# Long-convolution mixing block with layer norms and a 64-expert MoE layer

A Trainium2 kernel in raw Bass, and a series of changes to it. Each change is traced through the code, then its result is given.

The kernel runs in three phases over 4096 token rows of 512 features. For each of 32 tiles of 128 rows, the scalar engine normalises the rows, the tensor engine transposes and convolves them, the vector engine forms the residual `x1`, and the second norm `xn` goes to `xn_rows` and through `router`, whose logits mark six experts per token. The second phase reloads each tile, runs the shared expert with weights split into a high and a low part, and builds a list of up to 128 rows per expert. The third phase takes the 64 experts in turn: the pool engine gathers rows into `xg`, the tensor engine multiplies them by weights streamed through `ring`, and the scaled result is added to `out` by an accumulating DMA. All engines have their own streams, and counting semaphores order the hand-overs of SBUF slots and PSUM banks.

## The inputs

The reference program's inputs, by name, type and shape:

~~~text
x: float32 [16, 256, 512]
fside_S2_0: float32 [256]
ctx_2048: float32 [16, 256, 512]
L0_xattn_k: float32 [32, 512]
L0_ffn_gate_w: float32 [64, 512]
L0_ffn_gate_up_proj: float32 [64, 512, 384]
L0_ffn_down_proj: float32 [64, 192, 512]
L0_ffn_shared_gate_w: float32 [384, 512]
L0_ffn_shared_up_w: float32 [384, 512]
L0_ffn_shared_down_w: float32 [512, 384]
~~~

## The kernel

This version passes the check below. Parts that the changes do not touch are left out, as marked.

~~~python
from contextlib import ExitStack
import numpy as np
import concourse.bass as bass
from concourse import mybir
F32 = mybir.dt.float32
F32R = mybir.dt.float32r
BF16 = mybir.dt.bfloat16
I32 = mybir.dt.int32
U32 = mybir.dt.uint32
ALU = mybir.AluOpType
ACT = mybir.ActivationFunctionType
AX = mybir.AxisListType
P = 128
B, D, L = 16, 256, 512
NH = 8
NT = D // NH
T = B * D
NC = L // P
E, K, CAP = 64, 6, 128
I = 192
SI = 2 * I
IH = I // 2
KVC = B * NH * NH
NF = CAP // 8
MOVE_AT = NF + 2
LIST_AT = NT - 3
EPS = 1e-5
FLOOR = -87.3
OTHER, MARK = 1.0, 2.0
LP = L + E
NW = 4
NG = 8
NY = 4
def build(nc, x, skip, ctx_in, k, gate_w, gate_up, down, sh_gate, sh_up, sh_down,
          c_sq, c_order, c_slot, out):
    xn_rows = nc.dram_tensor("xn_rows", [T + CAP, LP], F32, kind="Internal").ap()
    x1_rows = nc.dram_tensor("x1_rows", [T, L], F32, kind="Internal").ap()
    filters = nc.dram_tensor("filters", [NT, 3, L + P], F32, kind="Internal").ap()
    with ExitStack() as stack:
        def sb(name, shape, dt=F32):
            return stack.enter_context(nc.sbuf_tensor(name, shape, dt))
        def ps(name, banks=1):
            return stack.enter_context(nc.psum_tensor(name, [P, banks * 512], F32))
        def sem(name):
            return stack.enter_context(nc.semaphore(name))
# ... lines 46 to 103 left out
        YY = [ps(f"Y{n}", 2) for n in range(2)]
        Y = [YY[n // 2][:, n % 2 * 512:(n % 2 + 1) * 512] for n in range(4)]
        TA, TB, OT, DX = ps("TA"), ps("TB"), ps("OT"), ps("DX")
        DN = [OT, DX]
# ... lines 108 to 116 left out
        skip_ready = sem("skip_ready")
        b_xT_lo, b_hT_lo, sh_lo = sem("b_xT_lo"), sem("b_hT_lo"), sem("sh_lo")
        v_ready, w_ready = sem("v_ready"), sem("w_ready")
        vT_ps, cT_ps, dx_ps, vT_sb, cT_sb = sem("vT_ps"), sem("cT_ps"), sem("dx_ps"), sem("vT_sb"), sem("cT_sb")
        kv_ready, conv_done, z_done, o_done = sem("kv_ready"), sem("conv_done"), sem("z_done"), sem("o_done")
        dc_ready, xr_ready, oT_ps, x1_ready = sem("dc_ready"), sem("xr_ready"), sem("oT_ps"), sem("x1_ready")
        ln2_stats, ln2_mv, ln2_sd, ln2_rstd = sem("ln2_stats"), sem("ln2_mv"), sem("ln2_sd"), sem("ln2_rstd")
        xn_ready, xT_ps, xT_sb, logit_ps = sem("xn_ready"), sem("xT_ps"), sem("xT_sb"), sem("logit_ps")
        x1_out, xn_out = [sem("x1_out0"), sem("x1_out1")], [sem("xn_out0"), sem("xn_out1")]
        max_ready, sc_ready, s8_ready = sem("max_ready"), sem("sc_ready"), sem("s8_ready")
# ... lines 127 to 129 left out
        prob_ready, prob_out, order_in = sem("prob_ready"), sem("prob_out"), sem("order_in")
        place_ps, place_sb, first_ready, first_cut = sem("place_ps"), sem("place_sb"), sem("first_ready"), sem("first_cut")
        half_in, chosen_ready, chosen_cut, chosen_ps = sem("half_in"), sem("chosen_ready"), sem("chosen_cut"), sem("chosen_ps")
        pad_ready, tok_ready = sem("pad_ready"), sem("tok_ready")
        b_xn_in, b_x1_in = [sem("b_xn_in0"), sem("b_xn_in1")], [sem("b_x1_in0"), sem("b_x1_in1")]
        b_xT_ps, b_xT_sb, gate_ps, up_ps = sem("b_xT_ps"), sem("b_xT_sb"), sem("gate_ps"), sem("up_ps")
        b_silu, b_hid, b_hT_ps, b_hT_sb, b_down = sem("b_silu"), sem("b_hid"), sem("b_hT_ps"), sem("b_hT_sb"), sem("b_down")
        y_ready, y_out = sem("y_ready"), [sem("y_out0"), sem("y_out1")]
        idx_ready = sem("idx_ready")
        weights_in = [sem(f"weights_in{r}") for r in range(NW)]
        gathered = [sem(f"gathered{r}") for r in range(NG)]
        c_xT_ps, c_xT_sb, c_gu, c_silu = sem("c_xT_ps"), sem("c_xT_sb"), sem("c_gu"), sem("c_silu")
        c_hid, c_hT_ps, c_hT_sb, c_down = sem("c_hid"), sem("c_hT_ps"), sem("c_hT_sb"), sem("c_down")
        c_hT_lo, c_d_high, c_d_low = sem("c_hT_lo"), sem("c_d_high"), sem("c_d_low")
        eo_ready, added = sem("eo_ready"), sem("added")
        def rows(dram, h):
            return dram.rearrange("(b h i) l -> h b i l", b=B, i=NH)[h]
        def landed(n, s, each):
            return (n - s) * (each // 2) + each
        def among(n, *numbers):
            return isinstance(n, int) and n in numbers
        x_f = x.rearrange("b d l -> (b d) l")
        c_f = ctx_in.rearrange("b d l -> (b d) l")
        skip_v = skip.rearrange("(h i) -> h i", i=NH)
        n_up = SI // P
        def weights(sp, e, r):
            sp.dma_start(ring[:, r, 0:NC * SI].rearrange("p (c n) -> p c n", c=NC),
                         gate_up[e].rearrange("(c p) n -> p c n", p=P)).then_inc(weights_in[r], 16)
            sp.dma_start(ring[0:IH, r, NC * SI:].rearrange("p (c n) -> p c n", c=2),
                         down[e].rearrange("(c p) n -> p c n", p=IH)).then_inc(weights_in[r], 16)
        turn_bank = [TB, DX, TB, TB, Y[0], Y[1], TB, Y[2], Y[3], TB, Y[3]]
        n_turn = 2 * NC + n_up
        def shared_part(n):
            if n < 2 * NC:
                c, g = n // 2, n % 2
                return sh_gu[:, :, c, g * SI:(g + 1) * SI], turn_bank[n][:, 0:SI]
            return sh_d[:, :, n - 2 * NC, :], turn_bank[n][:, :]
        block = stack.enter_context(nc.Block())
        @block.sync
        def _(sp):
            def load_rows(h, s):
                sp.dma_start(xt[:, s, :], rows(x_f, h)).then_inc(tile_in[s], 16)
                sp.dma_start(ct[:, s, :], rows(c_f, h)).then_inc(tile_in[s], 16)
            def load_filter(h):
                parts, whole = filters[h, 0, 0:L], filters[h, 2, L - P:L]
                sp.dma_start(gr[:], bass.AP(parts.tensor, parts.offset, [[1, P], [L + P, 2], [1, L]])).then_inc(filter_in, 16)
                sp.dma_start(gr0[:], bass.AP(whole.tensor, whole.offset, [[1, P], [1, P]])).then_inc(filter_in, 16)
            def load_skip(h, s):
                row = skip_v[h]
                sp.dma_start(skip_c[:, s, :], bass.AP(row.tensor, row.offset, [[0, B], [1, NH], [1, 1]])).then_inc(skip_in[s], 16)
            sp.dma_start(kin, k).then_inc(k_in, 16)
            load_rows(0, 0)
            sp.dma_start(sq[:], c_sq).then_inc(consts_in, 16)
            sp.dma_start(gate_in[:], gate_w).then_inc(gate_w_in, 16)
            load_skip(0, 0)
            load_skip(1, 1)
# ... lines 186 to 196 left out
            sp.dma_start(out[T:T + CAP, :], zeros[:, 0:L]).then_inc(pads_out, 16)
            sp.dma_start(ring[:, 0, 0:n_up * L].rearrange("p (a l) -> p a l", a=n_up),
                         sh_gate.rearrange("(a p) l -> p a l", p=P)).then_inc(sh_gu_in, 16)
            sp.dma_start(ring[:, 1, 0:n_up * L].rearrange("p (a l) -> p a l", a=n_up),
                         sh_up.rearrange("(a p) l -> p a l", p=P)).then_inc(sh_gu_in, 16)
            sp.dma_start(ring[:, 2, 0:NC * SI].rearrange("p (a i) -> p a i", a=NC),
                         sh_down.rearrange("(a p) i -> p a i", p=P)).then_inc(sh_down_in, 16)
            def store(h, s):
                sp.wait_ge(x1_ready, h + 1)
                sp.dma_start(rows(x1_rows, h), x1[:, s, :]).then_inc(x1_out[s], 16)
                sp.wait_ge(xn_ready, h + 1)
                sp.dma_start(rows(xn_rows[0:T, 0:L], h), xn[:, s, :]).then_inc(xn_out[s], 16)
            def load_tile(h, s):
                sp.wait_ge(xr_ready, h - 1)
                load_rows(h, s)
                load_skip(h, s)
            def iteration(h, s):
                if not among(h, NT - 1):
                    sp.wait_ge(g_ready, h + 1)
                    load_filter(h + 1)
                if not among(h, NT - 3, NT - 2, NT - 1):
                    load_tile(h + 3, 1 - s)
                if not among(h, 0):
                    store(h - 1, 1 - s)
# ... lines 221 to 229 left out
            def b_load_xn(t, s):
                if among(t, 0, 1):
                    sp.wait_ge(xT_ps, NT - 1 + t)
                    sp.wait_ge(xn_out[s], NT // 2 * 16)
                else:
                    sp.wait_ge(b_xT_ps, t - 1)
                sp.dma_start(xn[:, s, :], rows(xn_rows[0:T, 0:L], t)).then_inc(b_xn_in[s], 16)
            def b_load_x1(t, s):
                sp.wait_ge(x1_out[s], landed(t, s, 16))
                sp.dma_start(xr[:, s, :], rows(x1_rows, t)).then_inc(b_x1_in[s], 16)
            def b_store(t, s):
                sp.wait_ge(y_ready, t + 1)
                sp.dma_start(rows(out[0:T, :], t), y[:, s, :]).then_inc(y_out[s], 16)
# ... lines 243 to 247 left out
            def b_iteration(t, s, fetch_xn=True, fetch_x1=True, expert=None):
                if fetch_xn:
                    b_load_xn(t + 2, s)
                if expert is not None:
                    weights(sp, expert, expert)
                if not among(t, 0):
                    b_store(t - 1, 1 - s)
                    if fetch_x1:
                        b_load_x1(t + 1, 1 - s)
            sp.wait_ge(z_done, NC * NT)
            sp.wait_ge(o_done, NC * NT)
            sp.dma_start(place, c_order).then_inc(order_in, 16)
            b_iteration(0, 0)
            b_iteration(1, 1)
# ... lines 262 to 272 left out
            b_iteration(MOVE_AT + 1, 1)
            sp.wait_ge(first_ready, NF)
            sp.dma_start(both[:, CAP:], firsts[E:2 * E, :]).then_inc(half_in, 16)
            with sp.Fori(MOVE_AT // 2 + 1, NT // 2 - 1) as i:
                b_iteration(i * 2, 0)
                b_iteration(i * 2 + 1, 1)
            b_iteration(NT - 2, 0, fetch_xn=False)
            b_iteration(NT - 1, 1, fetch_xn=False, fetch_x1=False)
            b_store(NT - 1, 1)
            with sp.Fori(0, E // NW - 1) as i:
                for r in range(NW):
                    sp.wait_ge(c_down, i * NW + r + 1)
                    weights(sp, i * NW + r + NW, r)
        @block.tensor
        def _(pe):
            pe.wait_ge(consts_in, 16)
            pe.wait_ge(gate_w_in, 16)
            for c in range(NC):
                last = pe.transpose(Y[0][:, c * E:(c + 1) * E], gate_in[:, c * P:(c + 1) * P], ident[0:E, 0:E])
            last.then_inc(w_ps, 1)
            def transposes(h, s):
                pe.wait_ge(v_ready, h + 1)
                for c in range(NC):
                    last = pe.transpose(TA[:, c * P:(c + 1) * P], v[:, s, c * P:(c + 1) * P], ident)
                last.then_inc(vT_ps, 1)
                for c in range(NC):
                    last = pe.transpose(TB[:, c * P:(c + 1) * P], ct[:, s, c * P:(c + 1) * P], ident)
                last.then_inc(cT_ps, 1)
                pe.wait_ge(w_ready, h + 1)
                pe.wait_ge(skip_ready, h + 1)
                pe.matmul(DX[:, :], skip_b[:, s, :], w[:, s, :], start=True, stop=True).then_inc(dx_ps, 1)
            def conv(h, s, c, half):
                u = h * NC + c
                if half == 0:
                    if c == 0:
                        pe.wait_ge(g_ready, h + 1)
                    if c < NC - 1:
# ... lines 310 to 325 left out
            def turn_o(h, s):
                pe.wait_ge(o_done, h * NC + NC)
                for c in range(NC):
                    last = pe.transpose(OT[:, c * P:(c + 1) * P], o[:, s, c, :], ident)
                last.then_inc(oT_ps, 1)
            def turn_xn(h, s):
                pe.wait_ge(xn_ready, h + 1)
                for c in range(NC):
                    last = pe.transpose(TA[:, c * P:(c + 1) * P], xn[:, s, c * P:(c + 1) * P], ident)
                last.then_inc(xT_ps, 1)
            def router(h, s):
                pe.wait_ge(xT_sb, h + 1)
                for c in range(NC):
                    last = pe.matmul(DX[:, 0:E], xT[:, s, c, :], gateT[:, c, :], start=(c == 0), stop=(c == NC - 1))
                last.then_inc(logit_ps, 1)
            def turn_weights(n):
                if n == 0:
                    pe.wait_ge(cT_sb, NT)
                elif n == 1:
                    pe.wait_ge(sc_ready, NT - 2)
                    pe.wait_ge(xr_ready, NT)
                elif n in (4, 5):
                    pe.wait_ge(z_done, NC * NT - 1)
                elif n in (7, 8):
                    pe.wait_ge(z_done, NC * NT)
                else:
                    before = max(m for m in range(n) if turn_bank[m] is turn_bank[n])
                    pe.wait_ge(sh_lo, before + 1)
                if n < 2 * NC:
                    c, g = n // 2, n % 2
                    pe.wait_ge(sh_gu_in, 32)
                    for a in range(n_up):
                        last = pe.transpose(turn_bank[n][:, a * P:(a + 1) * P],
                                            ring[:, g, a * L + c * P:a * L + (c + 1) * P], ident)
                else:
                    a = n - 2 * NC
                    pe.wait_ge(sh_down_in, 16)
                    for c in range(NC):
                        last = pe.transpose(turn_bank[n][:, c * P:(c + 1) * P],
                                            ring[:, 2, c * SI + a * P:c * SI + (a + 1) * P], ident)
                last.then_inc(w_ps, 1)
            def iteration(h, s):
                conv(h, s, 0, 0)
                conv(h, s, 0, 1)
                if not among(h, NT - 1):
                    pe.wait_ge(vT_sb, h + 1)
                    pe.wait_ge(cT_sb, h + 1)
                    if not among(h, 0, 1):
                        pe.wait_ge(xT_sb, h - 1)
                        pe.wait_ge(sc_ready, h - 1)
                    transposes(h + 1, 1 - s)
                else:
# ... lines 378 to 408 left out
                iteration(i * 2 + 4, 0)
            for h in range(NT - 3, NT):
                iteration(h, h % 2)
            def places(g):
                if g == 0:
                    pe.wait_ge(mask_ready, NT)
                    pe.wait_ge(dve_setup, 4)
                    pe.wait_ge(x1_ready, NT)
                    pe.wait_ge(sc_ready, NT)
                elif g >= 2:
                    pe.wait_ge(place_sb, g - 1)
                for n in range(4):
                    m = g * 4 + n
                    last = pe.matmul(DN[g % 2][:, n * P:(n + 1) * P], mask[:, 2 * m:2 * m + 2, :], ident16[:],
                                     start=True, stop=True)
                last.then_inc(place_ps, 1)
            def turn_chosen():
                pe.wait_ge(chosen_ready, NF)
                pe.wait_ge(b_hT_lo, LIST_AT - 1)
                pe.transpose(TB[:, SI:SI + E], chosen, ident[0:E, 0:E]).then_inc(chosen_ps, 1)
            def b_turn(t, s):
                pe.wait_ge(b_xn_in[s], landed(t, s, 16))
                for c in range(NC):
                    last = pe.transpose(TA[:, c * P:(c + 1) * P], xn[:, s, c * P:(c + 1) * P], ident)
                last.then_inc(b_xT_ps, 1)
            def b_half(t, s, g):
                for c in range(NC):
                    for a, b in ((0, 0), (0, 1), (1, 0)):
                        last = pe.matmul(Y[2 * s + g][:, 0:SI], xTs[:, s, a, c, :], sh_gu[:, b, c, g * SI:(g + 1) * SI],
                                         start=(c + a + b == 0), stop=(c == NC - 1 and a == 1))
                last.then_inc(up_ps if g else gate_ps, 1)
            def b_turn_hid(t, s):
                pe.wait_ge(b_hid, t + 1)
                if not among(t, 0):
                    pe.wait_ge(b_hT_lo, t)
                if among(t, LIST_AT):
                    pe.wait_ge(tok_ready, 1)
                for a in range(n_up):
                    last = pe.transpose(TB[:, a * P:(a + 1) * P], hid[:, s, a * P:(a + 1) * P], ident)
                last.then_inc(b_hT_ps, 1)
            def b_out(t, s):
                pe.wait_ge(b_hT_lo, t + 1)
                for c in range(n_up):
                    for a, b in ((0, 0), (0, 1), (1, 0)):
                        last = pe.matmul(DN[s][:, :], hTs[:, s, a, c, :], sh_d[:, b, c, :],
                                         start=(c + a + b == 0), stop=(c == n_up - 1 and a == 1))
                last.then_inc(b_down, 1)
            def b_iteration(t, s, last=False):
                pe.wait_ge(b_xT_lo, t + 1)
                if not last:
                    b_turn(t + 1, 1 - s)
                pe.wait_ge(b_hid, t - 1)
                b_half(t, s, 0)
                if among(t, LIST_AT):
                    turn_chosen()
                b_turn_hid(t - 1, 1 - s)
# ... lines 465 to 504 left out
                b_iteration(t, t % 2, last=(t == NT - 1))
            b_turn_hid(NT - 1, 1)
            pe.wait_ge(y_ready, NT - 2)
            b_out(NT - 1, 1)
            def c_turn(e, s, g):
                pe.wait_ge(gathered[g], (e - g) * (16 // NG) + 16)
                for c in range(NC):
                    last = pe.transpose(TA[:, c * P:(c + 1) * P], xg[g][:, c * P:(c + 1) * P], ident)
                last.then_inc(c_xT_ps, 1)
            def c_up(e, s, r, part):
                for c in range(2 * part, 2 * part + 2):
                    last = pe.matmul(Y[s][:, 0:SI], xT[:, s, c, :], ring[:, r, c * SI:(c + 1) * SI],
                                     start=(c == 0), stop=(c == NC - 1))
                if part:
                    last.then_inc(c_gu, 1)
            def c_turn_hid(e, s):
                pe.wait_ge(c_hid, e + 1)
                for a in range(2):
                    last = pe.transpose(TB[0:IH, a * P:(a + 1) * P], hid[:, s, a * IH:(a + 1) * IH], ident)
                last.then_inc(c_hT_ps, 1)
            def c_out(e, s):
                pe.wait_ge(c_d_low, e + 1)
                pe.wait_ge(c_hT_lo, e + 1)
                for c in range(2):
                    for a, b in ((0, 0), (0, 1), (1, 0)):
                        last = pe.matmul(DN[s][:, :], hTs[0:IH, s, a, c, :], c_d[:, s, b, c, :],
                                         start=(c + a + b == 0), stop=(c == 1 and a == 1))
                last.then_inc(c_down, 1)
            def c_iteration(e, g, first=False, last=False):
                s, r = g % 2, g % NW
                pe.wait_ge(c_xT_sb, e + 1)
                if not last:
                    c_turn(e + 1, 1 - s, (g + 1) % NG)
                pe.wait_ge(weights_in[r], (e - r) * 8 + 32)
                if not (first or among(e, 1)):
                    pe.wait_ge(c_hid, e - 1)
                c_up(e, s, r, 0)
# ... lines 542 to 562 left out
        def _(act):
# ... lines 564 to 568 left out
            def minus_mean1(h, s):
                act.wait_ge(tile_in[s], landed(h, s, 32))
                if not among(h, 0):
                    act.wait_ge(ln1_nb, h)
                if not among(h, 0, 1):
                    act.wait_ge(vT_ps, h - 1)
                    act.wait_ge(w_ready, h - 1)
                act.activation(v[:, s, :], xt[:, s, :], ACT.Copy, scale=-1.0 / L, accum_out=mean1[:]).then_inc(ln1_mean, 1)
            def squares1(h, s):
                act.wait_ge(ln1_mean, h + 1)
                act.activation(v[:, s, :], xt[:, s, :], ACT.Square, bias=mean1[:, 0:1], accum_out=var1[:]).then_inc(ln1_var, 1)
            def sqrt1(h):
                act.wait_ge(ln1_var, h + 1)
                if not among(h, 0):
                    act.wait_ge(ln1_rstd, h)
                act.activation(sd1[:], var1[:], ACT.Sqrt, bias=eps[:, 0:1], scale=1.0 / L).then_inc(ln1_sd, 1)
            def apply1(h, s):
                act.wait_ge(ln1_nb, h + 1)
                act.activation(v[:, s, :], xt[:, s, :], ACT.Identity, bias=nb1[:, 0:1], scale=rs1[:, 0:1]).then_inc(v_ready, 1)
            def filter_blocks(h, s):
                act.wait_ge(filter_in, h * 32 + 32)
                if not among(h, 0, 1):
                    act.wait_ge(conv_done, (h - 1) * NC)
                act.activation(toep0[:, s, :], gr0[:, ::-1], ACT.Copy)
                act.activation(toep[:, s, :, :], gr[:, :, ::-1], ACT.Copy).then_inc(g_ready, 1)
            def skip_block(h, s):
                act.wait_ge(skip_in[s], landed(h, s, 16))
                if not among(h, 0, 1):
                    act.wait_ge(dx_ps, h - 1)
                act.activation(skip_b[:, s, :], same_b, ACT.Copy, scale=skip_c[:, s, :]).then_inc(skip_ready, 1)
            def evacuate(h, s):
                act.wait_ge(vT_ps, h + 1)
                if not among(h, 0, 1):
                    act.wait_ge(kvp_ready, (h - 1) * NC)
                act.activation(vT[:, s, :, :].rearrange("p c n -> p (c n)"), TA[:, :], ACT.Copy).then_inc(vT_sb, 1)
                act.wait_ge(cT_ps, h + 1)
                if not among(h, 0, 1):
                    act.wait_ge(z_done, (h - 1) * NC)
                act.activation(cT[:, s, :, :].rearrange("p c n -> p (c n)"), TB[:, :], ACT.Copy).then_inc(cT_sb, 1)
            def kv_high_part(h, s, c):
                act.wait_ge(kvp_ready, h * NC + c + 1)
                if not among(h, 0, 1) and c == 0:
                    act.wait_ge(conv_done, (h - 1) * NC)
                act.activation(kv[:, s, 0, c, :], kvp[c], ACT.Copy).then_inc(kv_high, 1)
            def sqrt2(h):
                act.wait_ge(ln2_mv, h + 1)
                act.activation(sd2[:], mv2[:, 1:2], ACT.Sqrt, bias=eps[:, 0:1]).then_inc(ln2_sd, 1)
            def apply2(h, s):
                act.wait_ge(ln2_nb, h + 1)
                if not among(h, 0, 1):
                    act.wait_ge(xn_out[s], landed(h - 2, s, 16))
                act.activation(xn[:, s, :], x1[:, s, :], ACT.Identity, bias=nb2[:, 0:1], scale=rs2[:, 0:1]).then_inc(xn_ready, 1)
            def evacuate_xn(h, s):
                act.wait_ge(xT_ps, h + 1)
                if not among(h, 0, 1):
                    act.wait_ge(logit_ps, h - 1)
                act.activation(xT[:, s, :, :].rearrange("p c n -> p (c n)"), TA[:, :], ACT.Copy).then_inc(xT_sb, 1)
            def keep_scores(h):
                act.wait_ge(sc_ready, h + 1)
                act.activation(sc_all[:, bass.ds(h, 1), :].rearrange("p a e -> p (a e)"), sc[:, 0:E], ACT.Copy).then_inc(sc_kept, 1)
            def experts_mask(h):
                act.wait_ge(marked_ready, h + 1)
                mk = mask[:, bass.ds(h, 1), :].rearrange("p a e -> p (a e)")
                act.activation(mk, marked[:, 0:E], ACT.Relu, scale=1.0 / MARK).then_inc(mask_ready, 1)
            def shared_high(n):
                part, bank = shared_part(n)
                act.wait_ge(w_ps, n + 2)
                if n == 0:
                    act.wait_ge(conv_done, NC * (NT - 1))
                if n == 2 * NC:
                    act.wait_ge(conv_done, NC * NT)
                act.activation(part[:, 0, :], bank, ACT.Copy).then_inc(w_sb, 1)
# ... lines 641 to 689 left out
            def b_evacuate(t, s):
                act.wait_ge(b_xT_ps, t + 1)
                if not among(t, 0, 1):
                    act.wait_ge(up_ps, t - 1)
                act.activation(xTs[:, s, 0, :, :].rearrange("p c n -> p (c n)"), TA[:, :], ACT.Copy).then_inc(b_xT_sb, 1)
            def b_gate(t, s):
                act.wait_ge(gate_ps, t + 1)
                if not among(t, 0, 1):
                    act.wait_ge(b_hid, t - 1)
                act.activation(sg[:, s, :], Y[2 * s][:, 0:SI], ACT.Silu).then_inc(b_silu, 1)
            def b_evacuate_hid(t, s):
                act.wait_ge(b_hT_ps, t + 1)
                if not among(t, 0, 1):
                    act.wait_ge(b_down, t - 1)
                act.activation(hTs[:, s, 0, :, :].rearrange("p c n -> p (c n)"), TB[:, 0:SI], ACT.Copy).then_inc(b_hT_sb, 1)
            def b_iteration(t, s):
                if not among(t, NT - 1):
                    b_evacuate(t + 1, 1 - s)
                b_gate(t, s)
                if not among(t, 0):
                    b_evacuate_hid(t - 1, 1 - s)
# ... lines 711 to 741 left out
            def c_evacuate(e, s, first=False):
                act.wait_ge(c_xT_ps, e + 1)
                if first:
                    act.wait_ge(up_ps, NT)
                else:
                    act.wait_ge(c_gu, e - 1)
                act.activation(xT[:, s, :, :].rearrange("p c n -> p (c n)"), TA[:, :], ACT.Copy).then_inc(c_xT_sb, 1)
            def c_gate(e, s):
                act.wait_ge(c_gu, e + 1)
                if among(e, 0):
                    act.wait_ge(b_hid, NT)
                elif not among(e, 1):
                    act.wait_ge(c_hid, e - 1)
                act.activation(sg[:, s, 0:I], Y[s][:, 0:I], ACT.Silu).then_inc(c_silu, 1)
            def c_evacuate_hid(e, s):
                act.wait_ge(c_hT_ps, e + 1)
                if among(e, 0):
                    act.wait_ge(b_down, NT)
                elif not among(e, 1):
                    act.wait_ge(c_down, e - 1)
                act.activation(hTs[0:IH, s, 0, 0:2, :].rearrange("p c n -> p (c n)"), TB[0:IH, 0:2 * P], ACT.Copy).then_inc(c_hT_sb, 1)
            def c_down_high(e, r):
                s = r % 2
                act.wait_ge(weights_in[r], (e - r) * 8 + 32)
                if not among(e, 0, 1):
                    act.wait_ge(c_down, e - 1)
                act.activation(c_d[:, s, 0, :, :].rearrange("p c n -> p (c n)"), ring[0:IH, r, NC * SI:], ACT.Copy).then_inc(c_d_high, 1)
            def c_iteration(e, r, last=False):
                s = r % 2
                if not last:
                    c_evacuate(e + 1, 1 - s, first=(among(e, 0)))
                if not among(e, 0):
                    c_evacuate_hid(e - 1, 1 - s)
                c_gate(e, s)
                c_down_high(e, r)
# ... lines 777 to 801 left out
            def low_part(h, s, c):
                pool.wait_ge(kvp_ready, h * NC + c + 1)
                pool.wait_ge(kv_high, h * (NC - 1) + c + 1)
                if not among(h, 0, 1) and c == 0:
                    pool.wait_ge(conv_done, (h - 1) * NC)
                pool.tensor_tensor(kv[:, s, 1, c, :], kvp[c], kv[:, s, 0, c, :].bitcast(F32),
                                   ALU.subtract).then_inc(kv_ready, 1)
            def v_ctx(h, s):
                pool.wait_ge(v_ready, h + 1)
                if not among(h, 0, 1):
                    pool.wait_ge(dx_ps, h - 1)
                pool.tensor_tensor(w[:, s, :], v[:, s, :], ct[:, s, :], ALU.mult).then_inc(w_ready, 1)
# ... lines 814 to 831 left out
            def fetch(e):
                r = e % NG
                if e >= NG:
                    pool.wait_ge(eo_ready, e - NG + 1)
                pool.sem_inc(pool_turn, 1)
                pool.indirect_dma_start(out=xg[r], out_offset=None, in_=xn_rows,
                                        in_offset=bass.IndirectOffsetOnAxis(ap=idx_i[:, e:e + 1], axis=0),
                                        ).then_inc(gathered[r], 16)
            def add(e):
                pool.wait_ge(eo_ready, e + 1)
                if e:
                    pool.wait_ge(added, e * 16)
                pool.sem_inc(pool_turn, 1)
                pool.indirect_dma_start(out=out, out_offset=bass.IndirectOffsetOnAxis(ap=idx_i[:, e:e + 1], axis=0),
                                        in_=eo[e % NY], in_offset=None, compute_op=ALU.add).then_inc(added, 16)
# ... lines 847 to 860 left out
        def _(dve):
# ... lines 862 to 869 left out
            dve.wait_ge(consts_in, 16)
            dve.tensor_copy(ident16[:], ident).then_inc(dve_setup, 1)
            def rstd1(h):
                dve.wait_ge(ln1_sd, h + 1)
                if not among(h, 0):
                    dve.wait_ge(v_ready, h)
                dve.reciprocal(rs1[:], sd1[:]).then_inc(ln1_rstd, 1)
            def shift1(h):
                dve.wait_ge(ln1_rstd, h + 1)
                dve.tensor_scalar(nb1[:], mean1[:, 0:1], rs1[:, 0:1], None, ALU.mult).then_inc(ln1_nb, 1)
            def stats2(h, s):
                dve.wait_ge(x1_ready, h + 1)
                dve.bn_stats(st2[:], x1[:, s, :]).then_inc(ln2_stats, 1)
            def mean2(h):
                dve.wait_ge(ln2_stats, h + 1)
                if not among(h, 0):
                    dve.wait_ge(xn_ready, h)
                dve.sem_inc(dve_turn, 1)
                dve.bn_aggr(mv2[:], st2[:]).then_inc(ln2_mv, 1)
            def rstd2(h):
                dve.wait_ge(ln2_sd, h + 1)
                dve.reciprocal(rs2[:], sd2[:]).then_inc(ln2_rstd, 1)
            def shift2(h):
                dve.wait_ge(ln2_rstd, h + 1)
                dve.tensor_scalar(nb2[:], mv2[:, 0:1], rs2[:, 0:1], -1.0, ALU.mult, ALU.mult).then_inc(ln2_nb, 1)
            def times(h, s, c):
                dve.wait_ge(conv_done, h * NC + c + 1)
                if not (among(h, 0) and c < 2):
                    dve.wait_ge(o_done, h * NC + c - 1)
                m = cT[:, s, c, :].rearrange("p (b i) -> p b i", i=NH).unsqueeze(2).to_broadcast([P, B, NH, NH])
                dve.tensor_tensor(zz[c % 2].rearrange("p (b j i) -> p b j i", j=NH, i=NH),
                                  YY[c % 2][:, :].rearrange("p (b j i) -> p b j i", j=NH, i=NH), m, ALU.mult).then_inc(z_done, 1)
            def total(h, s, c):
                dve.wait_ge(z_done, h * NC + c + 1)
                dve.tensor_reduce(o[:, s, c, :], zz[c % 2].rearrange("p (n i) -> p n i", i=NH), AX.X, ALU.add).then_inc(o_done, 1)
            def skip_term(h, s):
                dve.wait_ge(dx_ps, h + 1)
                dve.tensor_tensor(DX[:, :], DX[:, :], ct[:, s, :], ALU.mult).then_inc(dc_ready, 1)
            def residual(h, s):
                dve.wait_ge(dc_ready, h + 1)
                if not among(h, 0, 1):
                    dve.wait_ge(x1_ready, h - 1)
                dve.tensor_tensor(xr[:, s, :], DX[:, :], xt[:, s, :], ALU.add).then_inc(xr_ready, 1)
            def add_x1(h, s):
                dve.wait_ge(oT_ps, h + 1)
                dve.wait_ge(xr_ready, h + 1)
                if not among(h, 0, 1):
                    dve.wait_ge(x1_out[s], landed(h - 2, s, 16))
                dve.tensor_tensor(x1[:, s, :], OT[:, :], xr[:, s, :], ALU.add).then_inc(x1_ready, 1)
            def best_logit(h):
                dve.wait_ge(logit_ps, h + 1)
                dve.sem_inc(dve_turn, 1)
                dve.max(m8[:], DX[:, 0:E]).then_inc(max_ready, 1)
            def scores(h):
                dve.wait_ge(max_ready, h + 1)
                if not among(h, 0):
                    dve.wait_ge(sc_kept, h)
                dve.tensor_scalar(sc[:, 0:E], DX[:, 0:E], m8[:, 0:1], FLOOR, ALU.subtract, ALU.max).then_inc(sc_ready, 1)
            def best_scores(h):
                dve.wait_ge(sc_ready, h + 1)
                dve.sem_inc(dve_turn, 1)
                dve.max(s8[:], sc[:, 0:E]).then_inc(s8_ready, 1)
            def six_scores(h):
                dve.wait_ge(s8_ready, h + 1)
                dve.tensor_copy(s6[:, 0:K], s8[:, 0:K]).then_inc(s6_ready, 1)
            def experts_marked(h):
                dve.wait_ge(s6_ready, h + 1)
                if not among(h, 0):
                    dve.wait_ge(mask_ready, h)
                dve.sem_inc(dve_turn, 1)
                dve.match_replace(marked[:], s6[:], sc[:], MARK).then_inc(marked_ready, 1)
            def shared_low(n):
                part, bank = shared_part(n)
                dve.wait_ge(w_sb, n + 2)
                dve.tensor_tensor(part[:, 1, :], bank, part[:, 0, :].bitcast(F32), ALU.subtract).then_inc(sh_lo, 1)
# ... lines 945 to 1001 left out
                iteration(h, h % 2)
            with dve.Fori(0, 13) as i:
                iteration(i * 2 + 3, 1)
                iteration(i * 2 + 4, 0)
            for h in range(NT - 3, NT):
                iteration(h, h % 2)
            def order_places(g):
                dve.wait_ge(place_ps, g + 1)
                if g == 0:
                    dve.wait_ge(order_in, 16)
                dve.tensor_tensor(place[:, g * 512:(g + 1) * 512], place[:, g * 512:(g + 1) * 512], DN[g % 2][:, :],
                                  ALU.mult).then_inc(place_sb, 1)
            def first_best(n):
                if n == 0:
                    dve.wait_ge(place_sb, 4)
                else:
                    dve.wait_ge(first_cut, n)
                dve.sem_inc(dve_turn, 1)
                dve.max(firsts[:, n * 8:(n + 1) * 8], place).then_inc(first_ready, 1)
            def first_out(n):
                dve.wait_ge(first_ready, n + 1)
                dve.sem_inc(dve_turn, 1)
                dve.match_replace(place, firsts[:, n * 8:(n + 1) * 8], place, 0.0).then_inc(first_cut, 1)
            def chosen_best(n):
                if n == 0:
                    dve.wait_ge(first_ready, NF)
                    dve.wait_ge(half_in, 16)
                else:
                    dve.wait_ge(chosen_cut, n)
                dve.sem_inc(dve_turn, 1)
                dve.max(chosen[:, n * 8:(n + 1) * 8], both).then_inc(chosen_ready, 1)
            def chosen_out(n):
                dve.wait_ge(chosen_ready, n + 1)
                dve.sem_inc(dve_turn, 1)
                dve.match_replace(both, chosen[:, n * 8:(n + 1) * 8], both, 0.0).then_inc(chosen_cut, 1)
            def tokens():
                dve.wait_ge(chosen_ps, 1)
                dve.tensor_scalar(tok[:], TB[:, SI:SI + E], 0.0, slot_c[:, 0:1], ALU.is_equal, ALU.mult).then_inc(pad_ready, 1)
                dve.wait_ge(pad_ready, 1)
                dve.tensor_tensor(tok[:], tok[:], TB[:, SI:SI + E], ALU.subtract).then_inc(tok_ready, 1)
                dve.wait_ge(tok_ready, 1)
                dve.tensor_scalar(idx_i[:], tok[:], float(T), None, ALU.add).then_inc(idx_ready, 1)
            def b_rows_low(t, s):
                dve.wait_ge(b_xT_sb, t + 1)
                dve.tensor_tensor(xTs[:, s, 1, :, :].rearrange("p c n -> p (c n)"), TA[:, :],
                                  xTs[:, s, 0, :, :].rearrange("p c n -> p (c n)").bitcast(F32), ALU.subtract).then_inc(b_xT_lo, 1)
            def b_hidden_low(t, s):
                dve.wait_ge(b_hT_sb, t + 1)
                dve.tensor_tensor(hTs[:, s, 1, :, :].rearrange("p c n -> p (c n)"), TB[:, 0:SI],
                                  hTs[:, s, 0, :, :].rearrange("p c n -> p (c n)").bitcast(F32), ALU.subtract).then_inc(b_hT_lo, 1)
            def b_hidden(t, s):
                dve.wait_ge(b_silu, t + 1)
                dve.wait_ge(up_ps, t + 1)
                if not among(t, 0, 1):
                    dve.wait_ge(b_hT_ps, t - 1)
                dve.tensor_tensor(hid[:, s, :], Y[2 * s + 1][:, 0:SI], sg[:, s, :], ALU.mult).then_inc(b_hid, 1)
            def b_result(t, s):
                dve.wait_ge(b_down, t + 1)
                dve.wait_ge(b_x1_in[s], landed(t, s, 16))
                if not among(t, 0, 1):
                    dve.wait_ge(y_out[s], landed(t - 2, s, 16))
                dve.tensor_tensor(y[:, s, :], DN[s][:, :], xr[:, s, :], ALU.add).then_inc(y_ready, 1)
# ... lines 1064 to 1129 left out
            def c_hidden(e, s):
                dve.wait_ge(c_silu, e + 1)
                if among(e, 0):
                    dve.wait_ge(b_hT_ps, NT)
                elif not among(e, 1):
                    dve.wait_ge(c_hT_ps, e - 1)
                dve.tensor_tensor(hid[:, s, 0:I], Y[s][:, I:2 * I], sg[:, s, 0:I], ALU.mult).then_inc(c_hid, 1)
            def c_result(e, g):
                s, r = g % 2, g % NY
                dve.wait_ge(c_down, e + 1)
                if among(e, 0, 1):
                    dve.wait_ge(y_out[s], NT // 2 * 16)
                elif not among(e, *range(NY)):
                    dve.wait_ge(added, (e - NY + 1) * 16)
                dve.tensor_scalar(eo[r], DN[s][:, :], xg[g][:, bass.ds(e + L, 1)], None, ALU.mult).then_inc(eo_ready, 1)
            def c_hidden_low(e, s):
                dve.wait_ge(c_hT_sb, e + 1)
                dve.tensor_tensor(hTs[0:IH, s, 1, 0:2, :].rearrange("p c n -> p (c n)"), TB[0:IH, 0:2 * P],
                                  hTs[0:IH, s, 0, 0:2, :].rearrange("p c n -> p (c n)").bitcast(F32), ALU.subtract).then_inc(c_hT_lo, 1)
            def c_down_low(e, r):
                s = r % 2
                dve.wait_ge(c_d_high, e + 1)
                dve.tensor_tensor(c_d[:, s, 1, :, :].rearrange("p c n -> p (c n)"), ring[0:IH, r, NC * SI:],
                                  c_d[:, s, 0, :, :].rearrange("p c n -> p (c n)").bitcast(F32), ALU.subtract).then_inc(c_d_low, 1)
            def c_iteration(e, g):
                if not among(e, 0):
                    c_hidden_low(e - 1, (g - 1) % 2)
                c_hidden(e, g % 2)
                c_down_low(e, g % NW)
                if not among(e, 0):
                    c_result(e - 1, (g - 1) % NG)
# ... lines 1161 to 1167 left out
_INS = ['x', 'fside_S2_0', 'ctx_2048', 'L0_xattn_k', 'L0_ffn_gate_w', 'L0_ffn_gate_up_proj', 'L0_ffn_down_proj',
        'L0_ffn_shared_gate_w', 'L0_ffn_shared_up_w', 'L0_ffn_shared_down_w']
def constants():
    p = np.arange(P)
    b, j = p // NH, p % NH
    sq = np.stack([np.eye(P), b[:, None] == b[None]], 1).astype(np.float32)
    tile = np.arange(NT).reshape(1, NT // 2, 2).transpose(2, 0, 1)[:, :, :, None]
    order = T - ((b * D + j)[None, None, None, :] + NH * tile)
    order = np.broadcast_to(order.reshape(2, 1, T // 2), (2, E, T // 2)).astype(np.float32)
    return {"sq": sq, "order": order.reshape(P, T // 2), "slot": np.arange(P, dtype=np.float32).reshape(P, 1)}
def kernel(**inputs):
# ... lines 1179 to 1185 left out
    for name, value in data:
        a = _np.ascontiguousarray(value)
        arrays[f"in_{name}_dram"] = a
        args.append(nc.dram_tensor(f"in_{name}_dram", a.shape, _mybir.dt.from_np(a.dtype), kind="ExternalInput").ap())
    args.append(nc.dram_tensor("out_0_dram", (T + CAP, L), _mybir.dt.float32, kind="ExternalOutput").ap())
# ... lines 1191 to 1194 left out
~~~

## The check

Each version is built for the chip and then run in the instruction-level simulator with its race detector on. The run must end, and the outputs must be finite and agree with the reference within bounds. A version can fail by a data race (a PSUM bank conflict among them), a semaphore race, a deadlock, NaN or inf, wrong values, a read of memory that it has not written, or a refusal by the build. The simulator fills memory that was never written with NaN and refuses most reads of bytes that still belong to an earlier tile.

## Change 1, to the kernel above

~~~diff
--- before.py
+++ after.py
@@ -288,7 +288,7 @@
             pe.wait_ge(consts_in, 16)
             pe.wait_ge(gate_w_in, 16)
             for c in range(NC):
-                last = pe.transpose(Y[0][:, c * E:(c + 1) * E], gate_in[:, c * P:(c + 1) * P], ident[0:E, 0:E])
+                last = pe.transpose(Y[0][:, c * E:(c + 1) * E], gate_in[:, c::NC], ident[0:E, 0:E])
             last.then_inc(w_ps, 1)
             def transposes(h, s):
                 pe.wait_ge(v_ready, h + 1)
~~~

The one-time transposes of `gate_in` into `Y[0]` now take every `NC`-th column starting at `c`, where they took a contiguous block of `P` columns. Two things are to be checked: whether chunk `c` of `gateT` holds the same features as chunk `c` of `xT` when `router` multiplies them, and whether each slice `gate_in[:, c::NC]` is a `P`-column operand that `pe.transpose` accepts.

`pe.transpose` puts column j of its input slice on partition j of the output. With `gate_in[:, c::NC]` and `NC = 4`, partition p of block c in `Y[0]` receives feature 4p + c. The contiguous slice gave it feature 128c + p, the order that chunk c of `gateT` carried. `apply2` writes `xn` in the order of `x1`, and `turn_xn` cuts `xn[:, s, c * P:(c + 1) * P]`, so partition p of `xT[:, s, c, :]` is feature 128c + p. `router` sums the products over p and c. The features agree only where 127c = 3p, which is c = 0, p = 0 and c = 3, p = 127: 2 of 512 products are paired rightly.

Each slice `c::NC` of 512 columns has 128 entries. The Trainium skill's page "SBUF — State Buffer" says that a dim after the first is an element step along the partition, so a step of 4 is a legal operand.

The logits in `DX[:, 0:E]` are finite but wrong. `experts_marked` marks wrong experts, `mask` carries them into `places`, and `out` receives the wrong expert results.

Verdict: it gives wrong values.

Result: the version gave wrong values.

~~~text
output 0 (16, 256, 512): relative error 3.865e-01 (under 2e-2 is asked for); farthest at (1, 128, 308): -41.1725959777832 for 91.9140396118164
~~~

## Change 2, to the kernel above

~~~diff
--- before.py
+++ after.py
@@ -153,10 +153,10 @@
         skip_v = skip.rearrange("(h i) -> h i", i=NH)
         n_up = SI // P
         def weights(sp, e, r):
-            sp.dma_start(ring[:, r, 0:NC * SI].rearrange("p (c n) -> p c n", c=NC),
-                         gate_up[e].rearrange("(c p) n -> p c n", p=P)).then_inc(weights_in[r], 16)
-            sp.dma_start(ring[0:IH, r, NC * SI:].rearrange("p (c n) -> p c n", c=2),
-                         down[e].rearrange("(c p) n -> p c n", p=IH)).then_inc(weights_in[r], 16)
+            sp.dma_start(ring[:, r, 0:NC * SI],
+                         gate_up[e].rearrange("(p c) n -> p (c n)", p=P)).then_inc(weights_in[r], 16)
+            sp.dma_start(ring[0:IH, r, NC * SI:],
+                         down[e].rearrange("(p c) n -> p (c n)", p=IH)).then_inc(weights_in[r], 16)
         turn_bank = [TB, DX, TB, TB, Y[0], Y[1], TB, Y[2], Y[3], TB, Y[3]]
         n_turn = 2 * NC + n_up
         def shared_part(n):
@@ -288,7 +288,7 @@
             pe.wait_ge(consts_in, 16)
             pe.wait_ge(gate_w_in, 16)
             for c in range(NC):
-                last = pe.transpose(Y[0][:, c * E:(c + 1) * E], gate_in[:, c * P:(c + 1) * P], ident[0:E, 0:E])
+                last = pe.transpose(Y[0][:, c * E:(c + 1) * E], gate_in[:, c::NC], ident[0:E, 0:E])
             last.then_inc(w_ps, 1)
             def transposes(h, s):
                 pe.wait_ge(v_ready, h + 1)
@@ -356,7 +356,7 @@
                     pe.wait_ge(sh_gu_in, 32)
                     for a in range(n_up):
                         last = pe.transpose(turn_bank[n][:, a * P:(a + 1) * P],
-                                            ring[:, g, a * L + c * P:a * L + (c + 1) * P], ident)
+                                            ring[:, g, a * L + c:(a + 1) * L:NC], ident)
                 else:
                     a = n - 2 * NC
                     pe.wait_ge(sh_down_in, 16)
@@ -520,7 +520,7 @@
             def c_turn_hid(e, s):
                 pe.wait_ge(c_hid, e + 1)
                 for a in range(2):
-                    last = pe.transpose(TB[0:IH, a * P:(a + 1) * P], hid[:, s, a * IH:(a + 1) * IH], ident)
+                    last = pe.transpose(TB[0:IH, a * P:(a + 1) * P], hid[:, s, a:I:2], ident)
                 last.then_inc(c_hT_ps, 1)
             def c_out(e, s):
                 pe.wait_ge(c_d_low, e + 1)
@@ -617,7 +617,8 @@
                 act.wait_ge(ln2_nb, h + 1)
                 if not among(h, 0, 1):
                     act.wait_ge(xn_out[s], landed(h - 2, s, 16))
-                act.activation(xn[:, s, :], x1[:, s, :], ACT.Identity, bias=nb2[:, 0:1], scale=rs2[:, 0:1]).then_inc(xn_ready, 1)
+                act.activation(xn[:, s, :].rearrange("p (c q) -> p c q", c=NC), x1[:, s, :].rearrange("p (q c) -> p c q", c=NC),
+                               ACT.Identity, bias=nb2[:, 0:1], scale=rs2[:, 0:1]).then_inc(xn_ready, 1)
             def evacuate_xn(h, s):
                 act.wait_ge(xT_ps, h + 1)
                 if not among(h, 0, 1):
~~~

The change stores `xn` with its features regrouped by stride `NC`, and regroups the weight loads, the weight transposes and the `hid` slices in `c_turn_hid`. Two things are to be checked: whether every weight contracted with `xn` follows the feature order `apply2` writes, and whether `hid[:, s, a:I:2]` meets the rows of `down` that `weights` places in chunk `a` of `ring`.

`apply2` reads `x1` as `"p (q c) -> p c q"` and writes `xn` as `"p (c q) -> p c q"`, so position 128c + q of `xn` holds feature 4q + c. `turn_xn`, `b_turn` and `c_turn` cut blocks of 128 positions, so partition q of chunk c is feature 4q + c throughout. `gate_in[:, c::NC]` puts column 4q + c on partition q. `ring[:, g, a * L + c:(a + 1) * L:NC]` does the same inside each 512-column block of the shared weights. `"(p c) n -> p (c n)"` puts row 4q + c of `gate_up[e]` at `c * SI` on partition q, the slice `c_up` takes. All three weights meet `xn`; `x1` and its residual keep their order.

`down[e]` has 192 rows, and `p=IH` leaves c = 2, so chunk c on partition p holds row 2p + c, an order that `c_down_high` and `c_down_low` keep. `hid[:, s, a:I:2]` has 96 entries, and its transpose puts unit 2p + a on partition p of chunk a. `c_out` pairs equal chunks, so the rows meet. Each call of `weights` still adds 32 to `weights_in[r]`.

Verdict: it passes the check.

Result: the version passed the check.

## Change 3, on top of change 2

~~~diff
--- before.py
+++ after.py
@@ -288,7 +288,7 @@
             pe.wait_ge(consts_in, 16)
             pe.wait_ge(gate_w_in, 16)
             for c in range(NC):
-                last = pe.transpose(Y[0][:, c * E:(c + 1) * E], gate_in[:, c::NC], ident[0:E, 0:E])
+                last = pe.transpose(Y[0][:, c * E:(c + 1) * E], gate_in[:, c * P:(c + 1) * P], ident[0:E, 0:E])
             last.then_inc(w_ps, 1)
             def transposes(h, s):
                 pe.wait_ge(v_ready, h + 1)
~~~

The transposes of `gate_in` into `Y[0]` go back to contiguous blocks of `P` columns, while the other regrouped layouts stay. Two things are to be checked: whether chunk `c` of `gateT` lists its features in the order that `apply2` gives chunk `c` of `xn`, and whether the `NC` transposes together bring each column of `gate_in` into `Y[0]` exactly once.

In the version it starts from, `apply2` writes feature 4q + c at position 128c + q of `xn`, and this diff leaves that line alone. `turn_xn` cuts `xn[:, s, c * P:(c + 1) * P]`, so partition p of `xT[:, s, c, :]` is feature 4p + c. The transposes of `gate_in[:, c * P:(c + 1) * P]` now put feature 128c + p on partition p of block c in `Y[0]`, where `c::NC` put 4p + c. `router` multiplies partition by partition: at c = 1, p = 0 it multiplies feature 1 of the token by the gate weight of feature 128. Equality needs 3p = 127c, met only by c = 0, p = 0 and c = 3, p = 127, so 510 of 512 products are mispaired.

The four blocks cover columns 0 to 511 once each, so `Y[0]` has no gap and no repeat. The order alone is at fault.

The shared and expert weights still follow `xn`, but the logits in `DX[:, 0:E]` are wrong. `best_scores` and `experts_marked` then select wrong experts, and the rows added into `out` belong to the wrong lists.

Verdict: it gives wrong values.

Result: the version gave wrong values.

~~~text
output 0 (16, 256, 512): relative error 3.844e-01 (under 2e-2 is asked for); farthest at (1, 45, 149): -122.56202697753906 for 8.249295234680176
~~~
